# A change to a kernel

A Trainium2 kernel in raw Bass. Each change is traced through the code before it is run; then its result is given, and at the end why.

## The inputs

The reference program's inputs, by name, type and shape:

~~~text
L0_attn_x: float32 [16, 512, 128]
L0_attn_Wq: float32 [128, 128]
L0_attn_bq: float32 [128]
L0_attn_Wk: float32 [128, 128]
L0_attn_bk: float32 [128]
L0_attn_Wv: float32 [128, 128]
L0_attn_bv: float32 [128]
L0_attn_Wo: float32 [128, 128]
L0_attn_bo: float32 [128]
L0_attn_orf: float32 [32, 8]
L0_ffn_gate_W: float32 [128, 8]
L0_ffn_gate_b: float32 [8]
L0_ffn_W1: float32 [8, 128, 512]
L0_ffn_b1: float32 [8, 512]
L0_ffn_W2: float32 [8, 512, 128]
L0_ffn_b2: float32 [8, 128]
L0_c: float32 [16, 128]
L0_wmod: float32 [128, 768]
~~~

## The kernel

This version passes the check below. Parts that the changes do not touch are left out, as marked.

~~~python
from contextlib import ExitStack
import numpy as np
import concourse.bass as bass
from concourse import mybir
F32 = mybir.dt.float32
BF16 = mybir.dt.bfloat16
F32R = mybir.dt.float32r
I32 = mybir.dt.int32
ACT = mybir.ActivationFunctionType
ALU = mybir.AluOpType
AX = mybir.AxisListType
B, L, D = 16, 512, 128
NH, DH, M = 16, 8, 32
E, DFF = 8, 512
P = 128
LT = L // P
NT = B * LT
NC = NH * M // P
CW = D // NC
FC = DFF // P
NBLK = NT + E - 1
U = 8
R4 = 4
TURNS = -(-NBLK // U)
REST = NBLK - (TURNS - 1) * U
KNOWN = B - 3
EARLY = (KNOWN * L - E * (P - 1) + P - 1) // P // U * U
PITCH = NT * P + P
PADROW = E * PITCH
H2, X2, GT, ID, PW = 0, D, 2 * D, 3 * D, 3 * D + 8
NOROW = 1 << 20
FEPS = 1e-6
LNEPS = 1e-5
GMIN = 0.25
WB1, WB2 = DFF, DFF + FC
WB = WB2 + D
KP = P + 2
ROWS = 4
GA, SB, CB, GB = range(ROWS)
W_K, W_Q, W_V, W_O = (i * P for i in range(4))
W_ORF = 4 * P
W_GATE = W_ORF + P
W_BIAS = W_GATE + CW
W_CT = W_BIAS + 3
W_END = W_CT + B
C_ID, C_MASK, C_TRI, C_NORM = 0, P, 2 * P, 3 * P
C_PREF = C_NORM + P
C_LIST = C_PREF + E
C_NUM = C_LIST + E
C_PAD = C_NUM + LT
C_P = C_PAD + 1
C_END = C_P + 1
R_BO, R_GB = 0, D
R_END = R_GB + E
class Batch:
    def __init__(self, i, r):
        self.i, self.r = i, r
        self.v, self.half, self.par = 2 * i + r, i + r // 2, r % 2
    def __add__(self, n):
        return Batch(self.i, self.r + n)
def over_batches(eng, batch):
    batch(Batch(0, 0), first=True)
    batch(Batch(0, 1), second=True)
    batch(Batch(0, 2))
    with eng.Fori(1, B // 2 - 2) as i:
        batch(Batch(i, 1))
        batch(Batch(i, 2))
    batch(Batch(B // 2 - 2, 1), ahead=False)
    batch(Batch(B // 2 - 2, 2), ahead=False)
    batch(Batch(B // 2 - 1, 1), ahead=False, last=True)
class Steps:
    def __init__(self, eng, sem, base):
        self.eng, self.sem, self.base, self.n = eng, sem, base, 0
    def mark(self, instruction):
        instruction.then_inc(self.sem, 1)
        self.n += 1
    def wait(self):
        self.eng.wait_ge(self.sem, self.base + self.n)
def build(nc, x, weights, consts, rows, wmod, firsts, w2, out):
    lists = nc.dram_tensor("experts_lists", [PADROW + P, PW], F32).ap()
    mods = nc.dram_tensor("modulation_rows", [B, ROWS * D], F32).ap()
    with ExitStack() as ctx:
        def sb(name, shape, dt=F32):
            return ctx.enter_context(nc.sbuf_tensor(name, shape, dt))
        def pb(name):
            return ctx.enter_context(nc.psum_tensor(name, [P, 512], F32))
        def sem(name):
            return ctx.enter_context(nc.semaphore(name))
        xall = sb("xall", [P, NT, D])
        modb = sb("modb", [P, B, ROWS, D])
        wsb = sb("wsb", [P, W_END])
        csb = sb("csb", [P, C_END])
        rsb = sb("rsb", [P, R_END])
        firsts_sb = sb("firsts_sb", [P, E * WB])
        w2sb = sb("w2sb", [P, E * DFF])
        feat_w = sb("feat_w", [P, P])
        bv_cols = sb("bv_cols", [P, D])
        ones32 = sb("ones32", [P, CW])
        mhalf = sb("mhalf", [P, 2 * LT])
        padding = sb("padding", [P, PW])
        qf = sb("qf", [P, NC, L])
        wmod_sb = qf[:, :, :].rearrange("p c l -> p (c l)")[:, 0:6 * D]
        silu = sb("silu", [P, 3, B])
        modrow = sb("modrow", [B, ROWS, D])
        gsign = sb("gsign", [B, 2, D])
        ca1 = sb("ca1", [P, B])
# ... lines 107 to 151 left out
        endblk = sb("endblk", [P, E])
        done = sb("done", [P, E + 1])
        jump = sb("jump", [P, E])
        tab = sb("tab", [P, 2])
        tmp = sb("tmp", [P, 2, E])
        blk_e = sb("blk_e", [P, NBLK], I32)
        blk_row = sb("blk_row", [P, NBLK], I32)
        xin = [sb(f"xin{u}", [P, PW]) for u in range(U)]
        xT = [sb(f"xT{u}", [P, P]) for u in range(2)]
        firsts_c = [shared[:, u * WB2:(u + 1) * WB2] for u in range(R4)]
        g = [qf[:, u, :] for u in range(R4)]
        kf_row = kf[:, :, :, :].rearrange("p t c k -> p (t c k)")
        yb = [kf_row[:, u * D:(u + 1) * D] for u in range(U)]
        F = [pb("ps_feat0"), pb("ps_feat1")]
        KV, G = pb("ps_kv"), pb("ps_den")
        H, I = pb("ps_out"), pb("ps_gate")
        PJ = [pb("ps_proj0"), pb("ps_proj1")]
        HID = [F[0], F[1], KV, G]
        XT = H
        Y = PJ
        QB = [F[0], F[1], PJ[0], PJ[1]]
        Q_ORDER = (2, 3, 0, 1)
        counts = [G[:, 0:E], I[:, 2 * P + LT * E:2 * P + LT * E + E]]
        TB = [G, I]
        ident = csb[:, C_ID:C_ID + P]
        mask = csb[:, C_MASK:C_MASK + P]
        norm_w = csb[:, C_NORM:C_NORM + P]
        s_w = sem("weights_in")
        s_c = sem("consts_in")
        s_r = sem("rows_in")
        s_wm = sem("wmod_in")
        s_w1 = sem("w1_in")
        s_w2 = sem("w2_in")
        s_x = [sem("x_in_even"), sem("x_in_odd")]
        s_mrow = sem("mod_rows_out")
        s_mb = sem("mod_rows_in")
        s_set = sem("setup_step")
        s_pset = sem("pool_setup")
        s_fw = sem("feature_weights")
        s_silue = sem("silu_exp")
        s_silu = sem("silu_ready")
        s_modp = sem("mod_products")
        s_modr = sem("mod_rows_ready")
        s_cols = sem("mod_columns_ready")
        s_pad = sem("padding_out")
        s_ln1 = sem("ln1_step")
        s_ln2 = sem("ln2_step")
        s_var1 = sem("var1_ready")
        s_var2 = sem("var2_ready")
        s_rstd1 = sem("rstd1_ready")
        s_shift1 = sem("shift1_ready")
        s_rstd2 = sem("rstd2_ready")
        s_xn1 = sem("xn1_ready")
        s_xn2 = sem("xn2_ready")
        s_t1 = sem("xn1_transposed")
        s_hT = sem("hT_ready")
        s_bv = sem("bv_columns_ready")
        s_bop = sem("bv_product")
        s_bo = sem("bo_row_ready")
        s_proj = sem("projections")
        s_kst = sem("k_parts")
        s_qst = sem("q_parts")
        s_v = sem("v_ready")
        s_feat = sem("feature_products")
        s_exp = sem("features_ready")
        s_kv = sem("kv_product")
        s_kvT = sem("kvT_ready")
        s_kvt = sem("kv_transposed")
        s_kvm = sem("kvm_ready")
        s_eps = sem("kveps_ready")
        s_den = sem("den_product")
        s_num = sem("num_product")
        s_denp = sem("den_ready")
# ... lines 225 to 232 left out
        s_h2 = sem("h2_ready")
        s_h2t = sem("h2_transposed")
        s_h2T = sem("h2T_ready")
        s_gb = [sem("gate_rows_even"), sem("gate_rows_odd")]
        s_lg = sem("gate_product")
        s_lgT = sem("gateT_ready")
        s_lgt = sem("gate_transposed")
        s_rt = sem("routing_step")
        s_oh = sem("onehot_ready")
        s_rank = sem("rank_products")
        s_seen = sem("seen_updated")
        s_slot = sem("slots_ready")
        s_scat = [sem("rows_scattered_even"), sem("rows_scattered_odd")]
        s_end = sem("table_step")
        s_cnt = sem("count_product")
        s_tab = sem("table_columns")
        s_tabT = sem("table_transposed")
        s_cnti = sem("counts_ready")
        s_blk = sem("block_table_ready")
        s_xin = [sem(f"block_in{u}") for u in range(U)]
        s_bt = sem("block_transposed")
        s_bT = sem("block_T_ready")
        s_fc = sem("firsts_copied")
        s_hid = sem("hidden_product")
        s_gelu = sem("hidden_ready")
        s_y = sem("result_product")
        s_yb = sem("result_ready")
        s_yst = sem("result_step")
        s_yout = [sem(f"result_out{u}") for u in range(U)]
        block = ctx.enter_context(nc.Block())
        def apart(eng):
            eng.wait_ge(s_w, 16)
        def snapped(eng, value):
            return value if isinstance(value, int) else eng.snap(value)
        @block.sync
        def _(sp):
            sp.dma_start(wsb[:], weights).then_inc(s_w, 16)
            sp.dma_start(wmod_sb, wmod).then_inc(s_wm, 16)
            sp.dma_start(csb[:], consts).then_inc(s_c, 16)
            xv = x.rearrange("b (p t) d -> b p t d", t=LT)
            def load_x(b, parity):
                sp.dma_start(xall[:, bass.ds(b * LT, LT), :], xv[bass.ds(b, 1), :, :, :])\
                    .then_inc(s_x[parity], 16)
            load_x(0, 0)
            load_x(1, 1)
            sp.dma_start(rsb[:], rows).then_inc(s_r, 16)
            sp.wait_ge(s_modr, 1)
            sp.dma_start(mods, modrow[:, :, :].rearrange("b r d -> b (r d)")).then_inc(s_mrow, 16)
            sp.wait_ge(s_mrow, 16)
            sp.dma_start(modb[:, :, :, :].rearrange("p b r d -> p (b r d)"),
                         mods.rearrange("b n -> (b n)").unsqueeze(0).to_broadcast([P, B * ROWS * D]))\
                .then_inc(s_mb, 16)
            with sp.Fori(1, B // 2) as i:
                for parity in range(2):
                    sp.wait_ge(s_x[parity], 16 * i)
                    load_x(2 * i + parity, parity)
            sp.dma_start(firsts_sb[:], firsts).then_inc(s_w1, 16)
            sp.dma_start(w2sb[:, :].rearrange("p (e c d) -> p e c d", e=E, c=FC),
                         w2.rearrange("e (c p) d -> p e c d", p=P)).then_inc(s_w2, 16)
            sp.wait_ge(s_pset, 5)
            sp.dma_start(lists[PADROW:PADROW + P, :], padding[:]).then_inc(s_pad, 16)
            def load_block(k, u):
                row = sp.value_load(blk_row[0:1, bass.ds(k, 1)], min_val=0, max_val=PADROW)
                sp.dma_start(xin[u][:], lists[bass.ds(row, P), :]).then_inc(s_xin[u], 16)
            def load_next(i, u):
                sp.wait_ge(s_yout[u], 16 * i + 16)
                load_block(i * U + (U + u), u)
            def load_turns(start, stop):
                with sp.Fori(start, stop) as i:
                    for u in range(U):
                        load_next(i, u)
            def gate_rows(i, parity):
                sp.dma_start(pay[parity][:, :, GT:GT + D],
                             modb[:, bass.ds(2 * i + parity, 1), GB, :].to_broadcast([P, LT, D]))\
                    .then_inc(s_gb[parity], 16)
            sp.wait_ge(s_mb, 16)
            for parity in range(2):
                gate_rows(0, parity)
            with sp.Fori(1, B // 2 - 1) as i:
                for parity in range(2):
                    sp.wait_ge(s_scat[parity], 16 * LT * i)
                    gate_rows(i, parity)
            sp.wait_ge(s_scat[0], 16 * LT * (B // 2 - 1))
            gate_rows(B // 2 - 1, 0)
            sp.wait_ge(s_scat[1], 16 * LT * (KNOWN // 2))
            sp.wait_ge(s_blk, 1)
            for u in range(U):
                load_block(u, u)
            sp.wait_ge(s_scat[1], 16 * LT * (B // 2 - 1))
            gate_rows(B // 2 - 1, 1)
            load_turns(0, 2)
            sp.wait_ge(s_cnti, 1)
            for e in range(E):
                load_next(2, e)
                count = sp.value_load(cnt_i[0:1, e:e + 1], min_val=0, max_val=NT * P)
                sp.dma_start(lists[bass.ds(count + e * PITCH, P), :], padding[:]).then_inc(s_pad, 16)
            load_turns(3, EARLY // U - 1)
            for n in range(2):
                sp.wait_ge(s_scat[n], 16 * LT * B // 2)
            sp.wait_ge(s_pad, 16 * (E + 1))
            sp.wait_ge(s_blk, 2)
            load_turns(EARLY // U - 1, TURNS - 2)
            for u in range(REST):
                load_next(TURNS - 2, u)
        @block.gpsimd
        def _(pool):
            g_ = nc.gpsimd
            g_.memset(mhalf[:], -0.5).then_inc(s_pset, 1)
            g_.memset(padding[:], 0.0).then_inc(s_pset, 1)
            for n in range(2):
                g_.memset(pay[n][:, :, ID:PW], 0.0).then_inc(s_pset, 1)
            def rstd1_of(n, lo=0, hi=2 * LT, b=None):
                if b is not None:
                    apart(pool)
                    pool.wait_ge(s_xn1, b.v)
                pool.wait_ge(s_var1, n)
                g_.tensor_tensor(rstd1[:, lo:hi], ve1[:, lo:hi], mhalf[:, lo:hi], ALU.pow).then_inc(s_rstd1, 1)
                apart(pool)
                pool.wait_ge(s_rstd1, n)
                g_.tensor_tensor(shift1[:, lo:hi], mv1[:, lo:hi, 0], rstd1[:, lo:hi], ALU.mult).then_inc(s_shift1, 1)
            def rstd2_of(b, rows_of=None):
                if rows_of is not None:
                    pool.wait_ge(s_gb[rows_of.par], 16 * rows_of.half + 16)
                    apart(pool)
                pool.wait_ge(s_var2, b.v + 1)
                g_.tensor_tensor(rstd2[:], ve2[:], mhalf[:, 0:LT], ALU.pow).then_inc(s_rstd2, 1)
            def gated(b, first=False):
                ga = modb[:, bass.ds(b.v, 1), GA, :]
                if not first:
                    apart(pool)
                    pool.wait_ge(s_xb, b.v)
                g_.tensor_tensor(bog[:], rsb[:, R_BO:R_BO + D], ga.squeeze(1), ALU.mult).then_inc(s_bog, 1)
                apart(pool)
                pool.wait_ge(s_bog, b.v + 1)
                pool.wait_ge(s_xn1, b.v + 1)
                xt = xall[:, bass.ds(b.v * LT, LT), :]
                g_.tensor_tensor(xt, xt, bog[:, :].unsqueeze(1).to_broadcast([P, LT, D]), ALU.add)\
                    .then_inc(s_xb, 1)
                if not first:
                    apart(pool)
                    pool.wait_ge(s_op, b.v)
                g_.tensor_tensor(wo[:], wsb[:, W_O:W_O + D], ga.squeeze(1), ALU.mult).then_inc(s_wo, 1)
            def experts_input(b):
                h2 = pay[b.par][:, :, H2:H2 + D]
                apart(pool)
                pool.wait_ge(s_xn2, b.v + 1)
                g_.tensor_tensor(h2, xn2[:], modb[:, bass.ds(b.v, 1), CB, :].to_broadcast([P, LT, D]), ALU.mult)\
                    .then_inc(s_h2m, 1)
                apart(pool)
                pool.wait_ge(s_h2m, b.v + 1)
                g_.tensor_tensor(h2, h2, modb[:, bass.ds(b.v, 1), SB, :].to_broadcast([P, LT, D]), ALU.add)\
                    .then_inc(s_h2, 1)
            def scatter(b, tiles=range(LT)):
                value = snapped(pool, b.v + 1)
                apart(pool)
                pool.wait_ge(s_slot, value)
                for t in tiles:
                    g_.indirect_dma_start(out=lists, in_=pay[b.par][:, t, :], in_offset=None,
                                          out_offset=bass.IndirectOffsetOnAxis(ap=slot[b.par][:, t:t + 1], axis=0))\
                        .then_inc(s_scat[b.par], 16)
            def batch(b, first=False, second=False, last=False, ahead=True):
                if first:
                    pool.wait_ge(s_bo, 1)
                    pool.wait_ge(s_mb, 16)
                gated(b, first)
                if ahead and b.par == 0:
                    rstd1_of(b.half + 3, b=b + 2)
                if not first:
                    rstd2_of(b + -1, rows_of=None if second else b + -2)
                    experts_input(b + -1)
                if not first and not second:
                    scatter(b + -2)
            rstd1_of(1, 0, LT)
            rstd1_of(2, LT, 2 * LT)
            over_batches(pool, batch)
            end = Batch(0, B)
            rows_out = out.rearrange("b l d -> (b l) d")
            last_row = pool.to_reg(B * L - 1)
            def store(k):
                u = k % U
                pool.wait_ge(s_yb, k + 1)
                token = xin[u][:, ID:ID + 1].bitcast(I32)
                g_.indirect_dma_start(out=rows_out, in_=yb[u], in_offset=None,
                                      out_offset=bass.IndirectOffsetOnAxis(ap=token, axis=0),
                                      bounds_check=last_row, oob_is_err=False).then_inc(s_yout[u], 16)
            pool.wait_ge(s_gb[0], 16 * (B // 2))
            between = {5: lambda: rstd2_of(end + -1, rows_of=end + -1), 6: lambda: experts_input(end + -1)}
            for t in range(LT):
                between[1 + t] = lambda t=t: scatter(end + -2, [t])
                between[U + 2 + t] = lambda t=t: scatter(end + -1, [t])
            for k in range(NBLK):
                store(k)
                if k in between:
                    between[k]()
            for u in range(U):
                pool.wait_ge(s_yout[u], 16 * (TURNS if u < REST else TURNS - 1))
        @block.scalar
        def _(act):
            a = nc.scalar
            act.wait_ge(s_w, 16)
            a.activation(silu[:, 0, :], wsb[:, W_CT:W_CT + B], ACT.Exp, scale=-1.0).then_inc(s_silue, 1)
            def normalise1(b):
                act.wait_ge(s_shift1, b.v + 1 if isinstance(b.v, int) and b.v < 2 else b.half + 2)
                if not (isinstance(b.v, int) and b.v == 0):
                    act.wait_ge(s_t1, b.v)
                for t in range(LT):
                    at = b.par * LT + t
                    ins = a.activation(xn1[:, t, :], xall[:, bass.ds(b.v * LT + t, 1), :].squeeze(1), ACT.Identity,
                                       bias=shift1[:, at:at + 1], scale=rstd1[:, at:at + 1])
                ins.then_inc(s_xn1, 1)
            def modulate(b):
                act.wait_ge(s_t1, b.v + 1)
                a.activation(hT[:], H[:], ACT.Identity, bias=sa[:, bass.ds(b.v, 1)], scale=ca1[:, bass.ds(b.v, 1)])\
                    .then_inc(s_hT, 1)
            def k_parts(b):
                act.wait_ge(s_proj, 3 * b.v + 1)
                bias = wsb[:, W_BIAS:W_BIAS + 1]
                a.activation(kvals, PJ[0][:, :], ACT.Identity, bias=bias).then_inc(s_kst, 1)
                a.activation(ksqs, PJ[0][:, :], ACT.Square, bias=bias).then_inc(s_kst, 1)
            def q_parts(b):
                act.wait_ge(s_proj, 3 * b.v + 2)
                bias = wsb[:, W_BIAS + 1:W_BIAS + 2]
                a.activation(qvals[:], PJ[1][:, :], ACT.Identity, bias=bias).then_inc(s_qst, 1)
                a.activation(qsqs[:], PJ[1][:, :], ACT.Square, bias=bias).then_inc(s_qst, 1)
            def v_values(b):
                act.wait_ge(s_proj, 3 * b.v + 3)
                a.activation(v_sb[:], H[:, :].rearrange("p (t d) -> p t d", t=LT), ACT.Copy).then_inc(s_v, 1)
            def k_feature(b, c):
                act.wait_ge(s_feat, 2 * NC * b.v + c + 1)
                a.activation(kf[:, :, c, 0:P], QB[c][:, :].rearrange("p (t m) -> p t m", t=LT), ACT.Exp)\
                    .then_inc(s_exp, 1)
            def q_feature(b, n):
                act.wait_ge(s_feat, 2 * NC * b.v + NC + n + 1)
                a.activation(qf[:, Q_ORDER[n], :], QB[Q_ORDER[n]][:, :], ACT.Exp).then_inc(s_exp, 1)
            def h2T_copy(b):
                act.wait_ge(s_h2t, b.v + 1)
                a.activation(h2T[:], I[:], ACT.Copy).then_inc(s_h2T, 1)
            def gateT(b):
                act.wait_ge(s_lg, b.v + 1)
                a.activation(lgT[:], I[:, 0:P], ACT.Copy).then_inc(s_lgT, 1)
            def batch(b, first=False, second=False, last=False, ahead=True):
# ... lines 474 to 477 left out
                k_feature(b, 3)
                if not first and not second:
                    h2T_copy(b + -2)
                q_feature(b, 0)
# ... lines 482 to 485 left out
                q_feature(b, 3)
                if not first and not second:
                    gateT(b + -2)
                if not last:
# ... lines 490 to 496 left out
                a.activation(den[:], G[:], ACT.Identity, bias=kveps[:, 1:2]).then_inc(s_denp, 1)
                if not (isinstance(b.v, int) and b.v + 2 >= B):
                    normalise1(b + 2)
            start = Batch(0, 0)
            normalise1(start)
            act.wait_ge(s_cols, 1)
# ... lines 503 to 506 left out
            over_batches(act, batch)
            end = Batch(0, B)
            def copy_xT(k, u):
                act.wait_ge(s_bt, k + 1)
                a.activation(xT[u % 2][:], XT[:, 0:P], ACT.Copy).then_inc(s_bT, 1)
            def turn(i, last=False, between={}):
                for u in range(REST if last else U):
                    if not (last and u == REST - 1):
                        copy_xT(i * U + (u + 1), u + 1)
                    act.wait_ge(s_hid, i * U + (u + 1))
                    for c in range(FC):
                        ins = a.activation(g[u % R4][:, c * P:(c + 1) * P], HID[u % R4][:, c * P:(c + 1) * P],
                                           ACT.Gelu, bias=firsts_c[u % R4][:, WB1 + c:WB1 + c + 1])
                    ins.then_inc(s_gelu, 1)
                    for step in between.get(u, []):
                        step()
# ... lines 523 to 526 left out
            turn(1, between={
                1: [lambda: h2T_copy(end + -1)],
                2: [lambda: gateT(end + -1)]})
            with act.Fori(2, TURNS - 1) as i:
                turn(i)
            turn(TURNS - 1, last=True)
        @block.vector
        def _(dve):
            v = nc.vector
            def moments(s, st, mv, ve, ready, half=0.5):
                v.tensor_tensor(mv[:, :, 0:2], st[:, :, 1:3], st[:, :, 4:6], ALU.add)
                s.mark(v.tensor_tensor(mv[:, :, 2], st[:, :, 1], st[:, :, 4], ALU.subtract))
                s.wait()
                v.tensor_scalar(mv[:, :, 0], mv[:, :, 0], half, None, ALU.mult)
                v.tensor_scalar(mv[:, :, 1], mv[:, :, 1], 1.0 / D, LNEPS, ALU.mult, ALU.add)
                s.mark(v.tensor_tensor(mv[:, :, 2], mv[:, :, 2], mv[:, :, 2], ALU.mult))
                s.wait()
                v.scalar_tensor_tensor(out=ve, in0=mv[:, :, 2], scalar=0.25, in1=mv[:, :, 1],
                                       op0=ALU.mult, op1=ALU.add).then_inc(ready, 1)
            def x_stats(b, slot):
                for t in range(LT):
                    ins = v.bn_stats(st1[:, slot * LT + t, :], ln_row(b, 0, t))
                return ins
            def first_moments(n, lo=0, hi=2 * LT, marked=None):
                s = Steps(dve, s_ln1, 3 * n)
                s.mark(marked)
                s.wait()
                if not (isinstance(n, int) and n < 2):
                    dve.wait_ge(s_shift1, n)
                moments(s, st1[:, lo:hi, :], mv1[:, lo:hi, :], ve1[:, lo:hi], s_var1, half=-0.5)
            def ln_row(b, which, t):
                if which:
                    return pay[b.par][:, t, X2:X2 + D]
                return xall[:, bass.ds(b.v * LT + t, 1), :].squeeze(1)
            def normalise2(b, first=False):
                dve.wait_ge(s_rstd2, b.v + 1)
                if not first:
                    dve.wait_ge(s_h2m, b.v)
                for t in range(LT):
                    ins = v.tensor_scalar(xn2[:, t, :], ln_row(b, 1, t), mv2[:, t, 0:1], rstd2[:, t:t + 1],
                                          ALU.subtract, ALU.mult)
                ins.then_inc(s_xn2, 1)
            v.memset(ones32[:], 1.0).then_inc(s_set, 1)
            v.memset(kf[:, :, :, P:KP], FEPS).then_inc(s_set, 1)
            v.memset(ones_bf[:], 1.0).then_inc(s_set, 1)
            v.memset(seen[:], 0.0).then_inc(s_set, 1)
            dve.wait_ge(s_silue, 1)
            v.tensor_scalar(silu[:, 1, :], silu[:, 0, :], 1.0, None, ALU.add).then_inc(s_set, 1)
            dve.wait_ge(s_set, 5)
            v.reciprocal(silu[:, 2, :], silu[:, 1, :]).then_inc(s_set, 1)
            dve.wait_ge(s_set, 6)
            v.tensor_tensor(silu[:, 0, :], silu[:, 2, :], wsb[:, W_CT:W_CT + B], ALU.mult).then_inc(s_silu, 1)
            dve.wait_ge(s_c, 16)
            v.tensor_copy(num[:], csb[:, C_NUM:C_NUM + LT]).then_inc(s_fw, 1)
            dve.wait_ge(s_pset, 4)
            v.tensor_copy(padding[:, ID:ID + 1].bitcast(I32), csb[:, C_PAD:C_PAD + 1]).then_inc(s_pset, 1)
            v.tensor_scalar(feat_w[:], wsb[:, W_ORF:W_ORF + P], float(DH ** -0.25), None, ALU.mult).then_inc(s_fw, 1)
            v.tensor_copy(tri[:], csb[:, C_TRI:C_TRI + P]).then_inc(s_fw, 1)
            dve.wait_ge(s_x[0], 16)
            first_moments(0, 0, LT, marked=x_stats(Batch(0, 0), 0))
            v.tensor_copy(bv_cols[:], wsb[:, W_BIAS + 2:W_BIAS + 3].to_broadcast([P, D])).then_inc(s_bv, 1)
            dve.wait_ge(s_modp, 1)
            v.tensor_copy(sa[:], F[0][:, 0:B])
            v.tensor_scalar(ca1[:], F[0][:, B:2 * B], 1.0, None, ALU.add).then_inc(s_cols, 1)
            v.tensor_copy(modrow[:, SB, :], G[0:B, 0:D])
            v.tensor_scalar(modrow[:, CB, :], G[0:B, D:2 * D], 1.0, None, ALU.add)
            gates = [(n, row, src[0:B, 2 * D:3 * D]) for n, (row, src) in enumerate(((GA, KV), (GB, G)))]
            for n, row, gate in gates:
                ins = v.tensor_scalar(gsign[:, n, :], gate, 0.0, 2.0, ALU.is_ge, ALU.mult)
            ins.then_inc(s_set, 1)
            dve.wait_ge(s_set, 7)
            v.tensor_scalar(gsign[:, :, :], gsign[:, :, :], -1.0, None, ALU.add).then_inc(s_set, 1)
            dve.wait_ge(s_set, 8)
            for n, row, gate in gates:
                ins = v.tensor_tensor(modrow[:, row, :], gate, gsign[:, n, :], ALU.mult)
            ins.then_inc(s_set, 1)
            dve.wait_ge(s_set, 9)
            for n, row, gate in gates:
                ins = v.scalar_tensor_tensor(out=modrow[:, row, :], in0=modrow[:, row, :], scalar=GMIN,
                                             in1=gsign[:, n, :], op0=ALU.max, op1=ALU.mult)
            ins.then_inc(s_modr, 1)
            def kv_values(b, first=False):
                dve.wait_ge(s_kv, b.v + 1)
                if not first:
                    dve.wait_ge(s_denp, b.v)
                v.scalar_tensor_tensor(out=kvT[:, 0:P], in0=KV[:, 0:P], scalar=KV[:, P:P + 1], in1=mask,
                                       op0=ALU.add, op1=ALU.mult, accum_out=kvsum[:, 0:1])
                v.scalar_tensor_tensor(out=kvT[:, P:2 * P], in0=KV[:, 256:256 + P], scalar=float(L * FEPS), in1=mask,
                                       op0=ALU.add, op1=ALU.mult, accum_out=kvsum[:, 1:2]).then_inc(s_kvT, 1)
                dve.wait_ge(s_kvT, b.v + 1)
                v.tensor_scalar(kveps[:], kvsum[:], FEPS, None, ALU.mult).then_inc(s_eps, 1)
            def attention(b):
                dve.wait_ge(s_denp, b.v + 1)
                v.reciprocal(rden[:], den[:]).then_inc(s_rden, 1)
                dve.wait_ge(s_rden, b.v + 1)
                dve.wait_ge(s_num, b.v + 1)
                v.scalar_tensor_tensor(out=oT[:], in0=KV[:], scalar=kveps[:, 0:1], in1=rden[:],
                                       op0=ALU.add, op1=ALU.mult).then_inc(s_oT, 1)
            def residual(b, bank=H):
                dve.wait_ge(s_op, b.v + 1)
                dve.wait_ge(s_xb, b.v + 1)
                if not (isinstance(b.half, int) and b.half == 0):
                    dve.wait_ge(s_scat[b.par], 16 * LT * b.half)
                v.tensor_tensor(pay[b.par][:, :, X2:X2 + D], bank[:, :].rearrange("p (t d) -> p t d", t=LT),
                                xall[:, bass.ds(b.v * LT, LT), :], ALU.add).then_inc(s_x2, 1)
            def second_stats(b):
                value = snapped(dve, b.v + 1)
                apart(dve)
                dve.wait_ge(s_x2, value)
                s = Steps(dve, s_ln2, 3 * b.v)
                for t in range(LT):
                    ins = v.bn_stats(st2[:, t, :], ln_row(b, 1, t))
                s.mark(ins)
                s.wait()
                moments(s, st2, mv2, ve2[:], s_var2)
            def experts(b):
                s = Steps(dve, s_rt, 8 * b.v)
                tb = lambda r: r.unsqueeze(1).to_broadcast([P, LT, E])
                eb = lambda r: r.unsqueeze(2).to_broadcast([P, LT, E])
                dve.wait_ge(s_lgt, b.v + 1)
                s.mark(v.tensor_tensor(lg[:], I[:, P:2 * P].rearrange("p (t c) -> p t c", t=LT)[:, :, 0:E],
# ... lines 648 to 652 left out
                s.wait()
                s.mark(v.tensor_tensor(eq[:], eq[:], tb(csb[:, C_PREF:C_PREF + E]), ALU.mult))
                s.wait()
                s.mark(v.tensor_reduce(out=top[:], in_=eq[:], op=ALU.max, axis=AX.X))
                s.wait()
                v.tensor_tensor(oh[:], eq[:], eb(top[:, :]), ALU.is_equal).then_inc(s_oh, 1)
            def slots(b):
# ... lines 660 to 662 left out
                s.mark(v.tensor_tensor(rk[:], I[:, 2 * P:2 * P + LT * E].rearrange("p (t e) -> p t e", t=LT),
                                       csb[:, C_LIST:C_LIST + E].unsqueeze(1).to_broadcast([P, LT, E]), ALU.add))
                s.wait()
                v.tensor_tensor(seen[:], seen[:], ohsum[:], ALU.add).then_inc(s_seen, 1)
                v.tensor_copy(pay[b.par][:, :, ID:ID + 1].bitcast(I32), num[:, :].unsqueeze(2))
                s.mark(v.tensor_tensor(rk[:], rk[:], oh[:], ALU.mult))
                s.wait()
                v.tensor_scalar(num[:], num[:], float(L), None, ALU.add)
                s.mark(v.tensor_reduce(out=slot_f[:], in_=rk[:], op=ALU.add, axis=AX.X))
                s.wait()
                v.tensor_copy(slot[b.par][:], slot_f[:]).then_inc(s_slot, 1)
            def early_counts():
                dve.wait_ge(s_cnt, 1)
                v.tensor_copy(cnt_b[:], counts[0]).then_inc(s_end, 1)
                steps[0] += 1
            def table(part):
                s = Steps(dve, s_end, steps[0])
                if part == 1:
                    dve.wait_ge(s_cnt, 2)
                    v.tensor_copy(cnt_i[:], counts[1]).then_inc(s_cnti, 1)
                    s.mark(v.tensor_scalar(nblk[:], counts[1], float(P - 1), None, ALU.add))
                    s.wait()
                    s.mark(v.tensor_copy(cnt_b[:], nblk[:]))
                s.wait()
                s.mark(v.tensor_scalar(cnt_b[:], cnt_b[:], P.bit_length() - 1, None, ALU.arith_shift_right))
                s.wait()
                s.mark(v.tensor_copy(nblk[:], cnt_b[:]))
# ... lines 690 to 695 left out
                v.scalar_tensor_tensor(out=jump[:], in0=nblk[:], scalar=-1.0, in1=done[:, 1:E + 1],
                                       op0=ALU.mult, op1=ALU.add)
                s.mark(v.tensor_tensor_scan(out=endblk[:], data0=ones32[:, 0:E], data1=nblk[:], initial=0.0,
                                            op0=ALU.mult, op1=ALU.add))
                s.wait()
                s.mark(v.tensor_tensor(jump[:], jump[:], done[:, 0:E], ALU.subtract))
                s.wait()
                s.mark(v.tensor_scalar(jump[:], jump[:], float(PITCH // P), None, ALU.add))
                s.wait()
                number = csb[:, C_P:C_P + 1]
                v.scalar_tensor_tensor(out=tmp[:, 0, :], in0=endblk[:], scalar=number, in1=ones32[:, 0:E],
                                       op0=ALU.is_le, op1=ALU.mult, accum_out=tab[:, 0:1])
                s.mark(v.scalar_tensor_tensor(out=tmp[:, 1, :], in0=endblk[:], scalar=number, in1=jump[:],
                                              op0=ALU.is_le, op1=ALU.mult, accum_out=tab[:, 1:2]))
                s.wait()
                v.tensor_scalar(tab[:, 0:1], tab[:, 0:1], float(E - 1), None, ALU.min)
                s.mark(v.tensor_scalar(tab[:, 1:2], tab[:, 1:2], number, done[:, 0:1], ALU.add, ALU.add))
                s.wait()
                v.tensor_scalar(tab[:, 1:2], tab[:, 1:2], float(P), float(PADROW), ALU.mult, ALU.min)\
                    .then_inc(s_tab, 1)
                if part == 0:
                    s.mark(v.tensor_scalar(endblk[:], endblk[:], float(EARLY), None, ALU.min))
                    dve.wait_ge(s_tab, 1)
                    s.wait()
# ... lines 720 to 723 left out
            def table_rows(part):
                at, n = (0, EARLY) if part == 0 else (EARLY, NBLK - EARLY)
                dve.wait_ge(s_tabT, part + 1)
                v.tensor_copy(blk_e[0:1, at:at + n], TB[part][0:1, 0:n])
                v.tensor_copy(blk_row[0:1, at:at + n], TB[part][0:1, P:P + n]).then_inc(s_blk, 1)
                dve.wait_ge(s_blk, part + 1)
            def expert_of(k):
                return dve.value_load(blk_e[0:1, bass.ds(k, 1)], min_val=0, max_val=E - 1)
            expert = {}
            def copy_firsts(k):
                if k >= R4:
                    dve.wait_ge(s_gelu, k - (R4 - 1))
                v.tensor_copy(firsts_c[k % R4], firsts_sb[:, bass.ds(expert[k] * WB, WB2)]).then_inc(s_fc, 1)
                if k + 1 < NBLK:
                    expert[k + 1] = expert_of(k + 1)
            steps = [0]
            def batch(b, first=False, second=False, last=False, ahead=True):
# ... lines 741 to 748 left out
                if ahead:
                    if first:
                        dve.wait_ge(s_x[0], 32)
                        x_stats(b + 2, 0)
                        dve.wait_ge(s_x[1], 32)
                    elif second:
                        dve.wait_ge(s_x[0], 16 * (B // 2))
                        dve.wait_ge(s_x[1], 16 * (B // 2))
                    if b.par == 0:
                        first_moments(b.half + 2, marked=x_stats(b + 3, 1))
                    else:
                        x_stats(b + 3, 0)
                kv_values(b, first)
                if not first and not second:
                    experts(b + -2)
                if not first:
                    normalise2(b + -1, first=second)
                if not first and not second:
                    slots(b + -2)
                if last:
# ... lines 769 to 772 left out
                attention(b)
            start, end = Batch(0, 0), Batch(0, B)
            dve.wait_ge(s_x[1], 16)
            first_moments(1, LT, 2 * LT, marked=x_stats(start + 1, 1))
            dve.wait_ge(s_r, 16)
            dve.wait_ge(s_bop, 1)
            v.tensor_tensor(rsb[:, R_BO:R_BO + D], F[1][:, 0:D], rsb[:, R_BO:R_BO + D], ALU.add).then_inc(s_bo, 1)
            over_batches(dve, batch)
            def result(k):
                u = k % U
                y, e = yb[u], expert.pop(k)
                dve.wait_ge(s_y, k + 1)
                if k >= U:
                    dve.wait_ge(s_yout[u], 16 * (k // U))
                v.tensor_tensor(y, Y[k % 2][:, 0:D], firsts_sb[:, bass.ds(e * WB + WB2, D)], ALU.add)\
                    .then_inc(s_yst, 1)
                dve.wait_ge(s_yst, 2 * k + 1)
                v.tensor_tensor(y, y, xin[u][:, GT:GT + D], ALU.mult).then_inc(s_yst, 1)
                dve.wait_ge(s_yst, 2 * k + 2)
                v.tensor_tensor(y, y, xin[u][:, X2:X2 + D], ALU.add).then_inc(s_yb, 1)
            def turn(i, last=False, between={}):
                for u in range(REST if last else U):
                    k = i * U + u
                    if k + 2 < NBLK:
                        copy_firsts(k + 2)
                    if k >= 2:
                        result(k - 2)
                    for step in between.get(u, []):
                        step()
# ... lines 802 to 818 left out
        def _(pe):
            mm, tr = nc.tensor.matmul, nc.tensor.transpose
            pe.wait_ge(s_silu, 1)
            pe.wait_ge(s_wm, 16)
            sc = silu[:, 0, :]
            mm(KV[0:B, 0:3 * D], sc, wmod_sb[:, 0:3 * D], start=True, stop=True)
            mm(G[0:B, 0:3 * D], sc, wmod_sb[:, 3 * D:6 * D], start=True, stop=True)
            mm(F[0][:, 0:B], wmod_sb[:, 0:D], sc, start=True, stop=True)
            mm(F[0][:, B:2 * B], wmod_sb[:, D:2 * D], sc, start=True, stop=True).then_inc(s_modp, 1)
            pe.wait_ge(s_bv, 1)
            mm(F[1][:, 0:D], bv_cols[:], wsb[:, W_O:W_O + D], start=True, stop=True).then_inc(s_bop, 1)
            def transpose_xn(b, first=False):
                pe.wait_ge(s_xn1, b.v + 1)
                if not first:
                    pe.wait_ge(s_x2, b.v - 1)
                elif b.v:
                    pe.wait_ge(s_v, b.v)
                for t in range(LT):
                    ins = tr(H[:, t * P:(t + 1) * P], xn1[:, t, :], ident)
                ins.then_inc(s_t1, 1)
            def project(b, i, first=False):
                pe.wait_ge(s_hT, b.v + 1)
                if not first:
                    pe.wait_ge(s_exp, 2 * NC * b.v - NC + 1 + i)
                mm(PJ[i][:, :], wsb[:, i * P:(i + 1) * P], hT[:], start=True, stop=True).then_inc(s_proj, 1)
            def v_project(b):
                for t in range(LT):
                    ins = mm(H[:, t * P:(t + 1) * P], hT[:, t * P:(t + 1) * P], wsb[:, W_V:W_V + D],
                             start=True, stop=True)
                ins.then_inc(s_proj, 1)
            def k_features(b, first=False):
# ... lines 850 to 855 left out
                for t in range(LT):
                    tokens = slice(t * P, (t + 1) * P)
                    for c in range(NC):
                        at = slice(c * CW, (c + 1) * CW)
                        mm(QB[c][:, tokens], kvals[at, tokens], feat_w[at, :], start=True, stop=False)
                    for c in range(NC):
                        at = slice(c * CW, (c + 1) * CW)
# ... lines 863 to 865 left out
            def q_features(b):
                pe.wait_ge(s_exp, 2 * NC * b.v + NC)
                for c in Q_ORDER:
                    at = slice(c * CW, (c + 1) * CW)
                    mm(QB[c][:, :], feat_w[at, :], qvals[at, :], start=True, stop=False)
                for c in Q_ORDER:
                    at = slice(c * CW, (c + 1) * CW)
                    mm(QB[c][:, :], norm_w[at, :], qsqs[at, :], start=False, stop=True).then_inc(s_feat, 1)
# ... lines 874 to 888 left out
            def kv_transpose(b):
                pe.wait_ge(s_kvT, b.v + 1)
                for n in range(2):
                    ins = tr(G[:, n * P:(n + 1) * P], kvT[:, n * P:(n + 1) * P], ident)
                ins.then_inc(s_kvt, 1)
            def attend(b):
                pe.wait_ge(s_exp, 2 * NC * (b.v + 1))
                pe.wait_ge(s_kvm, b.v + 1)
                for c in range(NC):
                    ins = mm(G[c * CW:(c + 1) * CW, :], kvm[:, P + c * CW:P + (c + 1) * CW], qf[:, c, :],
                             start=True, stop=True)
                ins.then_inc(s_den, 1)
                for c in range(NC):
                    ins = mm(KV[c * CW:(c + 1) * CW, :], kvm[:, c * CW:(c + 1) * CW], qf[:, c, :],
                             start=True, stop=True)
                ins.then_inc(s_num, 1)
            def out_project(b, last=False, bank=H):
                pe.wait_ge(s_oT, b.v + 1)
                pe.wait_ge(s_wo, b.v + 1)
                if last:
                    pe.wait_ge(s_slot, B - 1)
                else:
                    pe.wait_ge(s_v, b.v + 2)
                for t in range(LT):
                    ins = mm(bank[:, t * P:(t + 1) * P], oT[:, t * P:(t + 1) * P], wo[:], start=True, stop=True)
                ins.then_inc(s_op, 1)
            def transpose_h2(b, first=False):
                pe.wait_ge(s_h2, b.v + 1)
                if not first:
                    pe.wait_ge(s_slot, b.v)
                for t in range(LT):
                    ins = tr(I[:, t * P:(t + 1) * P], pay[b.par][:, t, H2:H2 + D], ident)
                ins.then_inc(s_h2t, 1)
            def gate(b):
                pe.wait_ge(s_h2T, b.v + 1)
                for t in range(LT):
                    ins = mm(I[t * CW:(t + 1) * CW, 0:P], wsb[:, W_GATE:W_GATE + CW], h2T[:, t * P:(t + 1) * P],
                             start=True, stop=True)
                ins.then_inc(s_lg, 1)
            def gate_transpose(b):
                pe.wait_ge(s_lgT, b.v + 1)
                tr(I[:, P:2 * P], lgT[:], ident).then_inc(s_lgt, 1)
            def rank(b, first=False):
                pe.wait_ge(s_oh, b.v + 1)
                if not first:
                    pe.wait_ge(s_seen, b.v)
                out_ = I[:, 2 * P:2 * P + LT * E].rearrange("p (t e) -> p t e", t=LT)
                mm(out_, tri[:], oh[:], start=True, stop=False)
                for t in range(1, LT):
                    mm(out_[:, t:LT, :], ones_bf[:], oh[:, 0:LT - t, :], start=False, stop=False)
                mm(out_, ones_bf[:], seen[:, :].unsqueeze(1).to_broadcast([P, LT, E]), start=False, stop=True)\
                    .then_inc(s_rank, 1)
            def count(part):
                pe.wait_ge(s_seen, B if part else KNOWN)
                if part == 0:
                    pe.wait_ge(s_denp, B - 1)
                mm(counts[part], ones_bf[:], seen[:], start=True, stop=True).then_inc(s_cnt, 1)
            def table_transpose(part):
                pe.wait_ge(s_tab, part + 1)
                for n in range(2):
                    ins = tr(TB[part][0:1, n * P:(n + 1) * P], tab[:, n:n + 1], ident)
                ins.then_inc(s_tabT, 1)
            def batch(b, first=False, second=False, last=False, ahead=True):
                third = isinstance(b.v, int) and b.v == 2
                if last:
                    count(0)
                k_features(b, first)
                v_project(b)
                if not first and not second:
                    transpose_h2(b + -2, first=third)
                if not first:
# ... lines 960 to 962 left out
                q_features(b)
                if not first and not second:
                    gate(b + -2)
                if not last:
                    transpose_xn(b + 1, first)
                kv_product(b, first)
                if not last:
                    project(b + 1, 0)
                if not first and not second:
                    gate_transpose(b + -2)
                kv_transpose(b)
                if not last:
                    project(b + 1, 1)
                if not first and not second:
                    rank(b + -2, first=third)
                attend(b)
            pe.wait_ge(s_fw, 3)
            pe.wait_ge(s_set, 4)
            start, end = Batch(0, 0), Batch(0, B)
            transpose_xn(start, first=True)
            for i in range(2):
# ... lines 984 to 988 left out
            def transpose_block(k, u, loads):
                pe.wait_ge(s_xin[u % U], 16 * loads)
                tr(XT[:, 0:P], xin[u % U][:, H2:H2 + D], ident).then_inc(s_bt, 1)
            def hidden(k, u):
                pe.wait_ge(s_fc, k + 1)
                pe.wait_ge(s_bT, k + 1)
                for c in range(FC):
                    ins = mm(HID[u % R4][:, c * P:(c + 1) * P], firsts_c[u % R4][:, c * P:(c + 1) * P], xT[u % 2][:],
                             start=True, stop=True)
                ins.then_inc(s_hid, 1)
            def expert_of(k):
                return pe.value_load(blk_e[0:1, bass.ds(k, 1)], min_val=0, max_val=E - 1)
            def second(k, u, e, early=False):
                pe.wait_ge(s_gelu, k + 1)
                if not early:
                    pe.wait_ge(s_yst, 2 * k - 3)
                for c in range(FC):
                    ins = mm(Y[u % 2][:, 0:D], g[u % R4][:, c * P:(c + 1) * P], w2sb[:, bass.ds(e * DFF + c * D, D)],
                             start=(c == 0), stop=(c == FC - 1))
                ins.then_inc(s_y, 1)
            def turn(i, first=False, last=False, between={}):
                for u in range(REST if last else U):
                    k = i * U + u
                    if k - 2 == EARLY:
                        pe.wait_ge(s_blk, 2)
                    if not (first and u < 2):
                        e = expert_of(k - 2)
                    if first and u == 2:
                        pe.wait_ge(s_oT, B)
                    hidden(k, u)
                    if not (last and u == REST - 1):
                        transpose_block(k + 1, u + 1, i + 1 + (u + 1) // U)
                    if not (first and u < 2):
                        second(k - 2, (u - 2) % U, e, early=first and u < 4)
                    for step in between.get(u, []):
                        step()
# ... lines 1025 to 1043 left out
def program(nc, ins, outs):
    build(nc, *ins, *outs)
_OUT = (B, L, D)
def _constants():
    c = np.zeros((P, C_END), np.float32)
    p = np.arange(P)
    c[:, C_ID:C_ID + P] = np.eye(P)
    c[:, C_MASK:C_MASK + P] = (p[:, None] % CW) // DH == p[None, :] // M
    c[:, C_TRI:C_TRI + P] = p[:, None] < p[None, :]
    for r in range(P):
# ... lines 1054 to 1061 left out
def kernel(L0_attn_x, L0_attn_Wq, L0_attn_bq, L0_attn_Wk, L0_attn_bk, L0_attn_Wv, L0_attn_bv, L0_attn_Wo,
# ... lines 1063 to 1089 left out
    aps = [nc.dram_tensor(n, v.shape, mybir.dt.from_np(v.dtype), kind="ExternalInput").ap()
           for n, v in arrays.items()]
    out = nc.dram_tensor("out", _OUT, F32, kind="ExternalOutput").ap()
# ... lines 1093 to 1096 left out
~~~

## The check

Each version is built for the chip and then run in the instruction-level simulator with its race detector on. The run must end, and the outputs must be finite and agree with the reference within bounds. A version can fail by a data race, a semaphore race, a deadlock, NaN or inf, wrong values, a read of memory that it has not written, or a refusal by the build. The simulator fills memory that was never written with NaN and refuses most reads of bytes that still belong to an earlier tile.

## Change 1, to the kernel above

~~~diff
--- before.py
+++ after.py
@@ -23,6 +23,7 @@
 R4 = 4
 TURNS = -(-NBLK // U)
 REST = NBLK - (TURNS - 1) * U
+EARLY_ROWS = 4
 KNOWN = B - 3
 EARLY = (KNOWN * L - E * (P - 1) + P - 1) // P // U * U
 PITCH = NT * P + P
@@ -185,6 +186,7 @@
         s_x = [sem("x_in_even"), sem("x_in_odd")]
         s_mrow = sem("mod_rows_out")
         s_mb = sem("mod_rows_in")
+        s_mbl = sem("late_mod_rows_in")
         s_set = sem("setup_step")
         s_pset = sem("pool_setup")
         s_fw = sem("feature_weights")
@@ -266,26 +268,32 @@
             return value if isinstance(value, int) else eng.snap(value)
         @block.sync
         def _(sp):
-            sp.dma_start(wsb[:], weights).then_inc(s_w, 16)
-            sp.dma_start(wmod_sb, wmod).then_inc(s_wm, 16)
-            sp.dma_start(csb[:], consts).then_inc(s_c, 16)
             xv = x.rearrange("b (p t) d -> b p t d", t=LT)
             def load_x(b, parity):
                 sp.dma_start(xall[:, bass.ds(b * LT, LT), :], xv[bass.ds(b, 1), :, :, :])\
                     .then_inc(s_x[parity], 16)
+            sp.dma_start(wsb[:], weights).then_inc(s_w, 16)
             load_x(0, 0)
+            sp.dma_start(wmod_sb, wmod).then_inc(s_wm, 16)
+            sp.dma_start(csb[:], consts).then_inc(s_c, 16)
             load_x(1, 1)
             sp.dma_start(rsb[:], rows).then_inc(s_r, 16)
+            for b in range(2, EARLY_ROWS):
+                sp.wait_ge(s_x[b % 2], 16 * (b // 2))
+                load_x(b, b % 2)
+            def load_rows(lo, hi, landed):
+                sp.dma_start(modb[:, lo:hi, :, :].rearrange("p b r d -> p (b r d)"),
+                             mods[lo:hi, :].rearrange("b n -> (b n)").unsqueeze(0)
+                             .to_broadcast([P, (hi - lo) * ROWS * D])).then_inc(landed, 16)
             sp.wait_ge(s_modr, 1)
             sp.dma_start(mods, modrow[:, :, :].rearrange("b r d -> b (r d)")).then_inc(s_mrow, 16)
             sp.wait_ge(s_mrow, 16)
-            sp.dma_start(modb[:, :, :, :].rearrange("p b r d -> p (b r d)"),
-                         mods.rearrange("b n -> (b n)").unsqueeze(0).to_broadcast([P, B * ROWS * D]))\
-                .then_inc(s_mb, 16)
-            with sp.Fori(1, B // 2) as i:
+            load_rows(0, EARLY_ROWS, s_mb)
+            with sp.Fori(EARLY_ROWS // 2, B // 2) as i:
                 for parity in range(2):
                     sp.wait_ge(s_x[parity], 16 * i)
                     load_x(2 * i + parity, parity)
+            load_rows(EARLY_ROWS, B, s_mbl)
             sp.dma_start(firsts_sb[:], firsts).then_inc(s_w1, 16)
             sp.dma_start(w2sb[:, :].rearrange("p (e c d) -> p e c d", e=E, c=FC),
                          w2.rearrange("e (c p) d -> p e c d", p=P)).then_inc(s_w2, 16)
@@ -308,6 +316,7 @@
             sp.wait_ge(s_mb, 16)
             for parity in range(2):
                 gate_rows(0, parity)
+            sp.wait_ge(s_mbl, 16)
             with sp.Fori(1, B // 2 - 1) as i:
                 for parity in range(2):
                     sp.wait_ge(s_scat[parity], 16 * LT * i)
@@ -394,6 +403,8 @@
                 if first:
                     pool.wait_ge(s_bo, 1)
                     pool.wait_ge(s_mb, 16)
+                if isinstance(b.v, int) and b.v == 2:
+                    pool.wait_ge(s_mbl, 16)
                 gated(b, first)
                 if ahead and b.par == 0:
                     rstd1_of(b.half + 3, b=b + 2)
@@ -402,6 +413,7 @@
                     experts_input(b + -1)
                 if not first and not second:
                     scatter(b + -2)
+            pool.wait_ge(s_pset, 4)
             rstd1_of(1, 0, LT)
             rstd1_of(2, LT, 2 * LT)
             over_batches(pool, batch)
@@ -576,15 +588,15 @@
             v.reciprocal(silu[:, 2, :], silu[:, 1, :]).then_inc(s_set, 1)
             dve.wait_ge(s_set, 6)
             v.tensor_tensor(silu[:, 0, :], silu[:, 2, :], wsb[:, W_CT:W_CT + B], ALU.mult).then_inc(s_silu, 1)
+            dve.wait_ge(s_x[0], 16)
+            first_moments(0, 0, LT, marked=x_stats(Batch(0, 0), 0))
+            v.tensor_copy(bv_cols[:], wsb[:, W_BIAS + 2:W_BIAS + 3].to_broadcast([P, D])).then_inc(s_bv, 1)
+            v.tensor_scalar(feat_w[:], wsb[:, W_ORF:W_ORF + P], float(DH ** -0.25), None, ALU.mult).then_inc(s_fw, 1)
             dve.wait_ge(s_c, 16)
             v.tensor_copy(num[:], csb[:, C_NUM:C_NUM + LT]).then_inc(s_fw, 1)
             dve.wait_ge(s_pset, 4)
             v.tensor_copy(padding[:, ID:ID + 1].bitcast(I32), csb[:, C_PAD:C_PAD + 1]).then_inc(s_pset, 1)
-            v.tensor_scalar(feat_w[:], wsb[:, W_ORF:W_ORF + P], float(DH ** -0.25), None, ALU.mult).then_inc(s_fw, 1)
             v.tensor_copy(tri[:], csb[:, C_TRI:C_TRI + P]).then_inc(s_fw, 1)
-            dve.wait_ge(s_x[0], 16)
-            first_moments(0, 0, LT, marked=x_stats(Batch(0, 0), 0))
-            v.tensor_copy(bv_cols[:], wsb[:, W_BIAS + 2:W_BIAS + 3].to_broadcast([P, D])).then_inc(s_bv, 1)
             dve.wait_ge(s_modp, 1)
             v.tensor_copy(sa[:], F[0][:, 0:B])
             v.tensor_scalar(ca1[:], F[0][:, B:2 * B], 1.0, None, ALU.add).then_inc(s_cols, 1)
~~~

### Trace

1. Hunks in order.
 - A constant `EARLY_ROWS = 4` is added.
 - One new semaphore, `s_mbl`, is added.
 - The SP queue: x batch 0 is issued after `weights`. x batches 2 and 3 move ahead of the `s_modr` wait. The broadcast into `modb` splits into rows 0..3 on `s_mb` and rows 4..15 on `s_mbl`. The x loop starts at 2.
 - SP waits for `s_mbl` after `gate_rows(0, ...)`.
 - Pool waits for `s_mbl` at the batch with literal value 2.
 - Pool waits for `s_pset` 4 before the first `rstd1_of`.
 - The vector setup is reordered: moments of batch 0, `bv_cols` and `feat_w` come first, then `num`, `padding`, `tri`.

2. The x loads: does any batch load twice, or do two loads share a semaphore in flight? `load_x(0, 0)` and `load_x(1, 1)` give 16 each. The new loop runs b=2: wait `s_x[0]` 16*(2//2)=16, then load 2; b=3: wait `s_x[1]` 16, then load 3. The loop `Fori(2, 8)` begins at i=2: wait 32 on each parity and load 4 and 5; middle i=4 waits 64 and loads 8 and 9; last i=7 waits 112 and loads 14 and 15. Each semaphore ends at 128 = 16*(B//2), the value the vector engine awaits in `second`. Every load waits out its predecessor on the semaphore, which meets the Trainium skill's rule on DMA counts: only the full 16 means the data landed, and with loads in flight together on one semaphore a later one can fill the count that a wait takes for an earlier one. The vector waits of 16 and 32 are therefore each met by one set of loads.

3. Could SP now block earlier than before? Its first stops are `s_x` 16, met by already issued DMAs, and then `s_modr`. That needs the vector engine past `s_x[0]`, `s_c`, `s_pset` 4 and `s_modp`. `csb`, wmod and x0 are all issued before SP's first wait. `s_modp` needs `s_silu` and `s_wm`; `s_pset` 4 needs only pool memsets, which have no wait in front. `s_x[1]` and `s_r` are issued too. No cycle.

4. The two `modb` loads. `modb[:, lo:hi, :, :]` has 4 rows of ROWS*D=512 floats: 2048 floats, 8 KiB per partition; the other has 12 rows, 24 KiB. Both are contiguous along the partition, so the merge `(b r d)` has step 1. The source `mods[lo:hi, :]` is contiguous too, and broadcasts `(hi - lo) * ROWS * D` elements, the same count. Destination bytes are disjoint: rows 0..3 and 4..15. The source DRAM is written by the DMA on `s_mrow`, and `sp.wait_ge(s_mrow, 16)` stands before both loads on the same sequencer. Each load has its own semaphore.

5. Who reads `modb`, and under which wait? Pool at v=0: `s_mb` 16, then `gated` reads row 0. At v=1 `gated` reads row 1, `experts_input` row 0. At v=2 `over_batches` passes `Batch(0, 2)`, whose v is the int 2*0+2=2, so the new test fires and `s_mbl` is awaited before `gated` reads row 2. The Fori batches have a register v and skip the test, but follow it in program order: i=1 gives v=3 and 4, the last literal batch 15. The tail `experts_input(end + -1)` reads row 15, also later. Rows 0 to 3 are never read before `s_mb`, nor rows 4 and up before `s_mbl`.

6. The SP's own reads: `gate_rows(0, 0)` and `gate_rows(0, 1)` take rows 0 and 1 after `s_mb`; then `sp.wait_ge(s_mbl, 16)` precedes i=1, which reads rows 2 and 3, and later ones up to 15. Does the pool's wait for `s_mbl` depend on SP waiting for pool? `load_rows(EARLY_ROWS, B, s_mbl)` is issued after the x loop, whose only waits are `s_x`; no scatter or other pool signal precedes it. Closed.

7. The pool's first `rstd1_of(1, 0, LT)` reads `mhalf`. Formerly `s_var1` came after the vector engine's `dve.wait_ge(s_pset, 4)`; now `first_moments(0, ...)` precedes that wait, so `s_var1` 1 no longer covers the memset. The new `pool.wait_ge(s_pset, 4)` does: four pool memsets give 4, and the fifth increment, from `padding`, comes only after the vector engine has seen 4. Value 4 therefore cannot be reached without all four. The same wait orders the `pay` memsets before pool's later scatter reads.

8. What else lost an ordering through `s_var1`? Its chain no longer implies `s_c`. ACT's `normalise1` reads `xall`, `shift1`, `rstd1`: x0 is covered by `s_x[0]` on the vector engine, then `s_var1`, then `s_shift1`. PE uses `ident` in `transpose_xn`, but after `pe.wait_ge(s_fw, 3)`. Is `csb` still implied by it? The three increments are now `feat_w`, `num`, `tri`; the last two follow `dve.wait_ge(s_c, 16)`, so 3 needs all of them and `csb` landed. No printed wait uses `s_fw` 1 or 2. `norm_w` is read by PE later still.

9. The moved vector work. `bv_cols` and `feat_w` read `wsb`: the vector engine passed `s_silue`, which ACT raised after `act.wait_ge(s_w, 16)`, and the preceding silu product already read `wsb`. PE reads `bv_cols` after `s_bv`, `feat_w` after `s_fw` 3. `first_moments(0, ...)` uses `s_ln1` base 0; statistics are marked and waited for before `moments`, and `first_moments(1, ...)` still comes later with base 3. `s_var1` ordering 1 then 2 holds.

10. `padding[:, ID]` is written after `s_pset` 4, and SP waits for `s_pset` 5 before sending it; `num` is written before `slots` on the same queue, far ahead, with many waits between. `residual` and `slots` write `pay` columns long after `s_pset` 4 has been seen. Fine.

11. Could earlier `normalise1` touch bytes still in use? `wmod_sb` overlays `qf`, which ACT first writes in `q_feature`, after `s_feat` products that follow PE's modulation products. Lines 107 to 151 are unseen, so the placement of `xn1` cannot be checked there.

12. Weighing: no fault was found. The riskiest new access is pool's read of `mhalf`, closed by `pool.wait_ge(s_pset, 4)`, with the late `modb` rows next, closed by the wait at v=2 and by SP's own wait. The remaining doubt lies in left-out parts. The forecast is a pass.

Verdict before the run: it passes the check (chance of passing: 92 in 100).

### Result

The version passed the check. It also gave the right result on a Trainium2 chip.

## Why change 1 passed

A near version failed with a data race:

~~~text
RaceCondition: Single-core race (core 0)
READ(mhalf) without proper synchronization with prior op WRITE(mhalf) which is Pool instruction #5, but this READ is only synchronized with Pool instructions through #4.
Prior Instruction I-1114 :  PL Memset out=[dt.float32@mhalf_set:[[8, 128], [1, 8]]] mode=Const constant=3204448256  update:S[pool_setup]++1
Current Instruction I-1119 :  PL TensorTensor wait:S[var1_ready]>=1 out=[dt.float32@rstd1_set:[[8, 128], [1, 4]]] in=[dt.float32@ve1_set:[[8, 128], [1, 4]], dt.float32@mhalf_set:[[8, 128], [1, 4]]] op=AluOpType.pow  update:S[rstd1_ready]++1
~~~

From that version to this one:

~~~diff
--- before.py
+++ after.py
@@ -414,4 +414,5 @@
                 if not first and not second:
                     scatter(b + -2)
+            pool.wait_ge(s_pset, 4)
             rstd1_of(1, 0, LT)
             rstd1_of(2, LT, 2 * LT)
~~~

The place most likely to break is the first `rstd1_of(1, 0, LT)`, which reads `mhalf` on Pool after `g_.memset(mhalf[:], -0.5).then_inc(s_pset, 1)` on the same engine.

In the kernel before the change, the vector engine ran `dve.wait_ge(s_pset, 4)` before `first_moments(0, ...)`. Pool's wait on `s_var1` therefore also implied that the memset had completed. The change moves `first_moments(0, ...)` ahead of that wait, so `s_var1` at 1 no longer says anything about `mhalf`.

The near version lacks only `pool.wait_ge(s_pset, 4)`. Its message names exactly this pair: the memset on `mhalf` with `pool_setup`++, and the TensorTensor that waits only for `var1_ready`>=1. With the line present, 4 needs all four Pool memsets, because the fifth increment, on `padding`, is issued only after the vector engine has seen 4. The wait cannot hang, since no memset has a wait in front.

The deciding rule comes from the message: the checker does not count program order on Pool as completion. The Trainium skill's GPSIMD page warns of reads of partitions that a different core wrote. Here both operands start at partition 0, so each core reads its own partitions. Whether the near version would go wrong on a chip was not run.

The trace in hindsight. The forecast was right. Step 7 decided it: it saw that `s_var1` 1 "no longer covers the memset" and closed it with `pool.wait_ge(s_pset, 4)`, the very line the near version lacks. 

The recount agrees: each `s_x` ends at 8 loads times 16, which is 128; the `modb` parts are 8 KiB and 24 KiB; the literal batch 2 waits for `s_mbl` before row 2 is read. Step 11 left the placement of `xn1` open because the allocations are left out. The pass shows that the checker found no conflict there in this run.

To carry over. When work that raises a semaphore moves ahead of a wait on the same engine, check every consumer of that semaphore for writes which that wait used to cover, including writes by the consumer's own Pool engine.
